# A change to a kernel

A Trainium2 kernel in raw Bass. Each change is traced through the code before it is run; then its result is given, and at the end why.

## The inputs

From the reference program:

~~~python
kernel_name = 'mk_flamingo_gated_d1_seqx_r8_a8e2fe'
~~~

The reference program's inputs, by name, type and shape:

~~~text
x: float32 [4, 256, 256]
ctx_2048: float32 [4, 256, 256]
g_xattn: float32 [1]
g_ffn: float32 [1]
L0_xattn_ln_w: float32 [256]
L0_xattn_ln_b: float32 [256]
L0_xattn_wq: float32 [2048, 256]
L0_xattn_wq_scale: float32 []
L0_xattn_q_in_scale: float32 [256]
L0_xattn_wqx: float32 [2048, 256]
L0_xattn_wqx_scale: float32 []
L0_xattn_qx_in_scale: float32 [256]
L0_xattn_wk: float32 [1024, 256]
L0_xattn_wk_scale: float32 []
L0_xattn_k_in_scale: float32 [256]
L0_xattn_wv: float32 [1024, 256]
L0_xattn_wv_scale: float32 []
L0_xattn_v_in_scale: float32 [256]
L0_xattn_w_kv_x: float32 [2048, 256]
L0_xattn_qln_w: float32 [128]
L0_xattn_qln_b: float32 [128]
L0_xattn_kln_w: float32 [128]
L0_xattn_kln_b: float32 [128]
L0_xattn_qxln_w: float32 [128]
L0_xattn_qxln_b: float32 [128]
L0_xattn_kxln_w: float32 [128]
L0_xattn_kxln_b: float32 [128]
L0_xattn_wproj: float32 [256, 4096]
L0_xattn_proj_w_scale: float32 []
L0_xattn_proj_in_scale: float32 []
L0_xattn_proj_smooth: float32 [4096]
L0_ffn_gate_w: float32 [64, 256]
L0_ffn_gate_up_proj: float32 [64, 256, 192]
L0_ffn_down_proj: float32 [64, 96, 256]
L0_ffn_shared_gate_w: float32 [192, 256]
L0_ffn_shared_up_w: float32 [192, 256]
L0_ffn_shared_down_w: float32 [256, 192]
~~~

## The kernel

This version passes the check below. Parts that the changes do not touch are left out, as marked.

~~~python
import concourse.bass as bass
from concourse import mybir
from contextlib import ExitStack
def flamingo_kernel(nc: bass.Bass, t: dict, out: bass.AP):
    F32 = mybir.dt.float32
    F32R = mybir.dt.float32r
    BF16 = mybir.dt.bfloat16
    U16 = mybir.dt.uint16
    ALU = mybir.AluOpType
    ACT = mybir.ActivationFunctionType
    AX = mybir.AxisListType
    P = 128
    NB, SEQ, H = t["x"].shape
    D = t["L0_xattn_qln_w"].shape[0]
    G = t["L0_xattn_wk"].shape[0] // D
    HPG = t["L0_xattn_wq"].shape[0] // D // G
    T = NB * SEQ
    NT = T // P
    TPB = SEQ // P
    HC = H // P
    NTYPE = 2
    EPS = 1e-5
    E, _, I2 = t["L0_ffn_gate_up_proj"].shape
    I = I2 // 2
    SI = t["L0_ffn_shared_gate_w"].shape[0]
    K = 6
    CAP = 64
    NPAIR = E // 2
    RING = 4
    XW = H + E + 2
    FP8_MAX = 448.0
    SM_SCALE = float(D) ** -0.5
    assert (NB, SEQ, H, D, G, HPG) == (4, 256, 256, 128, 8, 2)
    SCALARS = ["L0_xattn_wq_scale", "L0_xattn_wk_scale", "L0_xattn_wv_scale", "L0_xattn_wqx_scale",
# ... lines 35 to 37 left out
    with ctx:
        def sb(name, shape, dt=F32, of=attn_mem):
            return of.enter_context(nc.sbuf_tensor(name, shape, dt))
        def sem(name):
            return ctx.enter_context(nc.semaphore(name))
# ... lines 43 to 58 left out
        LNW, LNB, INS, QW, KW, SMO = 0, 2, 4, 12, 16, 20
# ... lines 60 to 93 left out
        proj_ps = attn_mem.enter_context(nc.psum_tensor("proj_ps", [P, 2, 512], F32))
        s_ps = attn_mem.enter_context(nc.psum_tensor("s_ps", [P, 2, TPB, SEQ], F32))
        pT_ps = attn_mem.enter_context(nc.psum_tensor("pT_ps", [P, 2, TPB, SEQ], F32))
        aux_ps = attn_mem.enter_context(nc.psum_tensor("aux_ps", [P, 2, 512], F32))
        attn_mem.close()
        def sm(name, shape, dt=F32):
            return sb(name, shape, dt, of=ctx)
# ... lines 101 to 137 left out
        rows_dram = nc.dram_tensor("rows_dram", [T + 1, XW], F32, kind="Internal").ap()
        out_ps = ctx.enter_context(nc.psum_tensor("out_ps", [P, NT, H], F32))
        work_ps = ctx.enter_context(nc.psum_tensor("work_ps", [P, 4, 512], F32))
# ... lines 141 to 161 left out
        aux_filled = sem("aux_filled")
# ... lines 163 to 167 left out
        smooth_ready = sem("smooth_ready")
# ... lines 169 to 231 left out
        PRO = (["vec"] + [f"h{i}" for i in range(4)] + [f"ctx{i}" for i in range(4)]
               + [f"w{i}" for i in range(4)] + ["Tq", "Tk", "Tqx"])
        NPRO = len(PRO)
        assert NPRO % 2 == 0
        def fills(first, last):
            names = []
            for b in range(NB + last):
                prev, cur, nxt = not (first and b == 0), b < NB, not (last and b >= NB - 1)
                names += [("PVx", b)] * prev
                names += [("Tq", b), ("Tk", b)] * nxt
                names += [("W0", b), ("W1", b)] * (b == 2 and not last)
                names += [("Tqx", b)] * nxt + [("OP", b)] * prev
                names += [("W2", b), ("W3", b)] * (b == 2 and not last)
                names += [("WP0", b), ("WP1", b)] * (b == 0)
                names += [("PVs", b)] * cur
            return names
        FIRST, MID, LAST = fills(True, False), fills(False, False), fills(False, True)
        assert len(FIRST) % 2 == 0 and len(MID) % 2 == 0
        class Fill:
            def __init__(self, start, half, i):
                self.bank, self.filled, self.free = i % 2, start + (i + 1), half + i // 2
                self.drained = self.free + 1
        def pro_fill(name):
            return Fill(0, 0, PRO.index(name))
        def fill(g, kind, name, b, back=0):
            skipped = len(MID) - len(FIRST)
            if kind == "first":
                if back:
                    return pro_fill(name)
                return Fill(NPRO, NPRO // 2, FIRST.index((name, b)))
            names = LAST if kind == "last" and not back else MID
            return Fill(g * len(MID) + (NPRO - skipped), g * (len(MID) // 2) + (NPRO - skipped) // 2,
                        names.index((name, b)) - back * len(MID))
        def fill_before(g, kind, name, b):
            return fill(g, kind, name, b - 1) if b > 0 else fill(g, kind, name, NB - 1, back=1)
        def wait(eng, s, value):
            if not (isinstance(value, int) and value <= 0):
                eng.wait_ge(s, value)
        def steps(g, kind):
            last = kind == "last"
            for b in range(NB + last):
                yield b, not (kind == "first" and b == 0), b < NB, not (last and b >= NB - 1)
        def pair_slots(it, kind):
            for u in range(RING + (kind == "last")):
                yield (it * RING + u, u % RING, not (kind == "first" and u == 0), u < RING,
                       not (kind == "last" and u >= RING - 1))
        NIT = NPAIR // RING
# ... lines 279 to 283 left out
        def _(sp):
            sp.dma_start(x_sb[:, :, :], t["x"].rearrange("b (n p) h -> p (b n) h", p=P)).then_inc(x_loaded, 16)
            sp.wait_ge(rows_clear, 1)
            for name, row in (("L0_xattn_ln_w", 0), ("L0_xattn_ln_b", 2), ("L0_xattn_q_in_scale", 4),
                              ("L0_xattn_k_in_scale", 6), ("L0_xattn_v_in_scale", 8),
# ... lines 289 to 292 left out
                n = t[name].shape[0] // P
                sp.dma_start(vec_rows[row:row + n, :], t[name].rearrange("(r p) -> r p", p=P)).then_inc(vec_loaded, 16)
            for i, name in enumerate(SCALARS):
                sp.dma_start(scal[:, i:i + 1], t[name].partition_broadcast(P)).then_inc(scal_loaded, 16)
            sp.dma_start(ctx_raw, t["ctx_2048"].rearrange("b (n p) h -> p (b n) h", p=P)).then_inc(ctx_loaded, 16)
            def load_w(g):
                for name, n, at, off in w_srcs:
                    sp.dma_start(w_raw[:, at:at + n, :],
                                 t[name][bass.ds(g * (n * D) + off, n * D), :].rearrange("(r p) h -> p r h", p=P)
                                 ).then_inc(w_loaded, 16)
            def load_wp(g):
                for ty in range(NTYPE):
                    sp.dma_start(wp_raw[:, :, ty, :],
                                 t["L0_xattn_wproj"][:, bass.ds(g * (HPG * D) + ty * G * HPG * D, HPG * D)]
                                 .rearrange("(o p) d -> p o d", p=P)).then_inc(wp_loaded, 16)
            def load_pair(i, u):
                sp.dma_start(w_up[:, u, :, :, :].rearrange("p e c j -> p (e c) j"),
                             t["L0_ffn_gate_up_proj"][bass.ds(i * 2, 2), :, :].rearrange("e (c p) j -> p (e c) j", p=P)
                             ).then_inc(wx_loaded[u], 16)
                sp.dma_start(w_down[:, u, :, :],
                             t["L0_ffn_down_proj"][bass.ds(i * 2, 2), :, :].rearrange("e i h -> i e h")
                             ).then_inc(wx_loaded[u], 16)
            load_w(0)
            load_wp(0)
            sp.dma_start(gate_raw[:, :], t["L0_ffn_gate_w"]).then_inc(raw_loaded, 16)
            for i, name in enumerate(("L0_ffn_shared_gate_w", "L0_ffn_shared_up_w")):
                sp.dma_start(shared_raw[:, 2 * i:2 * i + 2, :], t[name].rearrange("(a p) h -> p a h", a=2)
# ... lines 320 to 322 left out
            for u in range(RING):
                load_pair(u, u)
            sp.wait_ge(aux_filled, PRO.index("w3") + 1)
            load_w(1)
            sp.wait_ge(aux_filled, fill(0, "first", "WP1", 0).filled)
            load_wp(1)
            sp.wait_ge(aux_filled, fill(0, "first", "W3", 2).filled)
            load_w(2)
            with sp.Fori(1, G - 2) as g:
                sp.wait_ge(aux_filled, fill(g, "mid", "WP1", 0).filled)
                load_wp(g + 1)
                sp.wait_ge(aux_filled, fill(g, "mid", "W3", 2).filled)
                load_w(g + 2)
            sp.wait_ge(aux_filled, fill(G - 2, "mid", "WP1", 0).filled)
            load_wp(G - 1)
            sp.wait_ge(f_const_ready, 3)
            sp.dma_start(rows_dram[T:T + 1, :], zero_row[:, :]).then_inc(rows_stored, 16)
            sp.wait_ge(scores_ready, 1)
            sp.dma_start(rows_dram[0:T, :].rearrange("(n p) w -> p n w", p=P), xs[:, :, :]).then_inc(rows_stored, 16)
            with sp.Fori(1, NIT) as it:
                for u in range(RING):
                    sp.wait_ge(down_done, it * RING + (u - RING + 1))
                    load_pair(it * RING + u, u)
            out_v = out.rearrange("b (n p) h -> p (b n) h", p=P)
            for n in range(0, NT, 2):
                sp.wait_ge(x2_ready, n + 2)
                sp.dma_start(out_v[:, n:n + 2, :], x_sb[:, n:n + 2, :]).then_inc(out_stored, 16)
            sp.wait_ge(out_stored, 16 * (NT // 2))
        @block.gpsimd
        def _(pool):
# ... lines 353 to 364 left out
            def link(ins):
                chain[0] += 1
                ins.then_inc(pool_chain, 1)
            def rstd_of(n, i, tt):
                pool.wait_ge(ss_ready, n * 2 + (tt + 1))
                pool.sem_inc(pool_turn, 1)
                nc.gpsimd.tensor_scalar(var6[:, tt, :], ss[:, tt, :], 1.0 / D, EPS, ALU.mult, ALU.add
                                        ).then_inc(pool_chain, 1)
                pool.wait_ge(pool_chain, n * 2 + (tt + 1))
                if not (isinstance(n, int) and n == 0):
                    pool.wait_ge(qk_normed, n * 2 + (tt - 1))
                nc.gpsimd.tensor_tensor(rstd[:, tt, :], var6[:, tt, :], minus_half[:, 0:6], ALU.pow
                                        ).then_inc(rstd_ready, 1)
            def p_norm(m, r):
                pool.wait_ge(rsum_ready, m + 1)
                pool.sem_inc(pool_turn, 1)
                for st in range(TPB):
                    ins = nc.gpsimd.tensor_scalar(p_sb[:, r, st, :], p_sb[:, r, st, :], rsum[:, r, st:st + 1], 1.0,
                                                  ALU.mult, ALU.mult)
                ins.then_inc(p_ready, 1)
            def round_cat(n, par, ty):
                pool.wait_ge(magic_ready, n * 2 + (ty + 1))
                nc.gpsimd.tensor_tensor(z_bf[:, ty, :], yc_bf[:, ty, :], mg_bf[:, ty, :], ALU.add).then_inc(catq_ready, 1)
                pool.wait_ge(catq_ready, n * 4 + (2 * ty + 1))
                nc.gpsimd.tensor_tensor(catq[:, par, ty * HPG:(ty + 1) * HPG, :].rearrange("p a b -> p (a b)"),
                                        z_bf[:, ty, :], mg_bf[:, ty, :], ALU.subtract).then_inc(catq_ready, 1)
            for tt in range(TPB):
                rstd_of(0, 0, tt)
            def body(g, kind):
                for b, prev, cur, nxt in steps(g, kind):
                    n = g * NB + b
                    for k in range(4):
                        m = g * 16 + (4 * b + k)
                        if (prev or k > 0) and (cur or k == 0):
                            p_norm(m - 1, (k - 1) % 4)
                        if nxt and k < 2:
                            rstd_of(n + 1, 0, k)
                        if prev and k == 0:
                            round_cat(n - 1, (b - 1) % 2, 0)
                        if prev and k == 2:
                            round_cat(n - 1, (b - 1) % 2, 1)
            body(0, "first")
            with pool.Fori(1, G - 1) as g:
                body(g, "mid")
# ... lines 409 to 415 left out
            nc.gpsimd.iota(from_end[:, :], pattern=[[-1, T]], base=T, channel_multiplier=0,
                           allow_small_or_imprecise_dtypes=True).then_inc(f_const_ready, 1)
            nc.gpsimd.iota(iota_t[:, :], pattern=[[1, T]], base=0, channel_multiplier=0,
                           allow_small_or_imprecise_dtypes=True).then_inc(f_const_ready, 1)
            pool.wait_ge(f_const_clear, 1)
            nc.gpsimd.affine_select(out=pick[:, :, :], in_=pick[:, :, :], compare_op=ALU.not_equal, fill=1.0,
# ... lines 422 to 424 left out
            pool.wait_ge(rows_stored, 32)
            def gathers(it, first):
                if not first:
                    for u in range(RING):
# ... lines 429 to 446 left out
        def _(act):
            def evac(f, out_, func, **kw):
                return nc.scalar.activation(out_, aux_ps[:, f.bank, :], func, **kw)
            act.wait_ge(vec_ready, 1)
            for i in range(4):
                f = pro_fill(f"h{i}")
                c, half = i // 2, i % 2
                act.wait_ge(aux_filled, f.filled)
                evac(f, yT[:, c, half * 512:(half + 1) * 512], ACT.Identity,
                     scale=vec[:, LNW + c:LNW + c + 1], bias=vec[:, LNB + c:LNB + c + 1]).then_inc(aux_free[f.bank], 1)
# ... lines 457 to 461 left out
            def w_hi(i, f):
                c, x = i // 2, i % 2
                dst = wT[:, 0, c, x * 512:(x + 1) * 512]
                act.wait_ge(aux_filled, f.filled)
                src = aux_ps[:, f.bank, :]
                if x == 0:
                    nc.scalar.activation(dst[:, 0:256], src[:, 0:256], ACT.Copy, scale=wscale[:, 0, c:c + 1])
                    nc.scalar.activation(dst[:, 256:384], src[:, 256:384], ACT.Copy, scale=wscale[:, 1, c:c + 1])
                    nc.scalar.activation(dst[:, 384:512], src[:, 384:512], ACT.Copy, scale=wscale[:, 2, c:c + 1]
                                         ).then_inc(whi_ready, 1)
                else:
                    nc.scalar.activation(dst[:, 0:256], src[:, 0:256], ACT.Copy, scale=wscale[:, 3, c:c + 1])
                    nc.scalar.activation(dst[:, 256:512], src[:, 256:512], ACT.Copy).then_inc(whi_ready, 1)
# ... lines 475 to 477 left out
            def squares(n, b4, tt):
                act.wait_ge(proj_done, n * 2 + (tt + 1))
                wait(act, ss_ready, n * 2 + (tt - 1))
                pv = proj_ps[:, :, :]
                nc.scalar.activation(sq[:, tt, :].rearrange("p (a b) -> p a b", a=2), pv[:, :, 0:3 * D],
                                     ACT.Square).then_inc(sq_ready, 1)
                nc.scalar.activation(v_sb[:, b4, tt, :, :], pv[:, :, 3 * D:4 * D], ACT.Copy).then_inc(v_ready, 1)
            def evac_Tq(n, par, ty, f):
                act.wait_ge(aux_filled, f.filled)
                w = QW + 2 * ty
                nc.scalar.activation(qT[:, par, ty, :, :].rearrange("p a b -> p (a b)"), aux_ps[:, f.bank, :],
                                     ACT.Identity, scale=vec[:, w:w + 1], bias=vec[:, w + 1:w + 2]
                                     ).then_inc(aux_free[f.bank], 1)
            def evac_Tk(n, par, f):
                act.wait_ge(aux_filled, f.filled)
                for ty in range(NTYPE):
                    w = KW + 2 * ty
                    ins = nc.scalar.activation(kT[:, par, ty, :], aux_ps[:, f.bank, ty * SEQ:(ty + 1) * SEQ],
                                               ACT.Identity, scale=vec[:, w:w + 1], bias=vec[:, w + 1:w + 2])
                ins.then_inc(aux_free[f.bank], 1)
# ... lines 498 to 502 left out
            def exps(m, r):
                act.wait_ge(max_ready, m + 1)
                wait(act, pT_filled, m - 3)
                for st in range(TPB):
                    ins = nc.scalar.activation(p_sb[:, r, st, :], s_ps[:, r % 2, st, :], ACT.Exp,
                                               bias=negmax[:, r, st:st + 1],
                                               accum_out=psum_row[:, r, st:st + 1])
                ins.then_inc(exp_done, 1)
            def y_of(n, ty, f):
                act.wait_ge(aux_filled, f.filled)
                wait(act, magic_ready, n * 2 + (ty - 1))
                for h in range(HPG):
                    ins = nc.scalar.activation(y_bf[:, ty, h * SEQ:(h + 1) * SEQ],
                                               aux_ps[:, f.bank, h * SEQ:(h + 1) * SEQ], ACT.Copy,
                                               scale=smooth_g[:, 2 * ty + h:2 * ty + h + 1])
                ins.then_inc(aux_free[f.bank], 1)
            def shared_T(n):
                act.wait_ge(shared_T_filled, n + 1)
                nc.scalar.activation(s_actT[:, n % 2, :, :].rearrange("p a s -> p (a s)"),
                                     work_ps[0:SI // 2, 3, 0:2 * P], ACT.Copy).then_inc(shared_T_ready, 1)
            def body(g, kind):
                for b, prev, cur, nxt in steps(g, kind):
                    n = g * NB + b
                    if prev:
                        act.wait_ge(smooth_ready, g + (1 if b > 0 else 0))
                        y_of(n - 1, 0, fill_before(g, kind, "PVs", b))
                    if cur:
                        exps(g * 16 + 4 * b, 0)
                    if nxt:
                        squares(n + 1, (b + 1) % NB, 0)
                    if cur:
                        exps(g * 16 + (4 * b + 1), 1)
                    if nxt:
                        squares(n + 1, (b + 1) % NB, 1)
                    if prev:
                        y_of(n - 1, 1, fill(g, kind, "PVx", b))
                    if cur:
                        exps(g * 16 + (4 * b + 2), 2)
                    if nxt:
                        evac_Tq(n + 1, (b + 1) % 2, 0, fill(g, kind, "Tq", b))
                        evac_Tk(n + 1, (b + 1) % 2, fill(g, kind, "Tk", b))
                    if b == 2 and kind != "last":
                        w_hi(0, fill(g, kind, "W0", b))
                        w_hi(1, fill(g, kind, "W1", b))
                    if cur:
                        exps(g * 16 + (4 * b + 3), 3)
                    if nxt:
                        evac_Tq(n + 1, (b + 1) % 2, 1, fill(g, kind, "Tqx", b))
                    if b == 2 and kind != "last":
                        w_hi(2, fill(g, kind, "W2", b))
                        w_hi(3, fill(g, kind, "W3", b))
                    if b == 0:
                        for i in range(2):
                            f = fill(g, kind, f"WP{i}", b)
                            act.wait_ge(aux_filled, f.filled)
                            nc.scalar.activation(wpT[:, 0, 2 * i:2 * i + 2, :].rearrange("p a b -> p (a b)"),
                                                 aux_ps[:, f.bank, :], ACT.Copy).then_inc(wphi_ready, 1)
# ... lines 560 to 587 left out
            def eo_hi(i, u):
                act.wait_ge(down_done, i + 1)
                wait(act, combined, i)
                nc.scalar.activation(eo[:, 0, :], work_ps[:, 3, 0:H], ACT.Copy, scale=w_slot[:, u % 2:u % 2 + 1]
                                     ).then_inc(eo_hi_ready, 1)
            def evac_gxT(i, u):
                act.wait_ge(gxT_filled, i + 1)
                wait(act, up_done, i - 1)
                nc.scalar.activation(gxT[:, u % 2, :, :].rearrange("p c s -> p (c s)"), work_ps[:, 0, 0:HC * P],
                                     ACT.Copy).then_inc(gxT_ready, 1)
            def silus(i):
                act.wait_ge(up_done, i + 1)
                nc.scalar.activation(silu_g[:, :], work_ps[:, 1, 0:I], ACT.Silu).then_inc(silu_ready, 1)
# ... lines 601 to 614 left out
        def _(dve):
            chain = [0]
            def link(ins):
                chain[0] += 1
                ins.then_inc(dve_chain, 1)
                dve.wait_ge(dve_chain, chain[0])
# ... lines 621 to 672 left out
            def w_lo(i, f, count):
                c, x = i // 2, i % 2
                hi = wT[:, 0, c, x * 512:(x + 1) * 512].bitcast(F32)
                lo = wT[:, 1, c, x * 512:(x + 1) * 512]
                src = aux_ps[:, f.bank, :]
                dve.wait_ge(whi_ready, count)
                if x == 0:
                    for a, e, ty in ((0, 256, 0), (256, 384, 1), (384, 512, 2)):
                        ins = nc.vector.scalar_tensor_tensor(lo[:, a:e], src[:, a:e], wscale[:, ty, c:c + 1],
                                                             hi[:, a:e], ALU.mult, ALU.subtract)
                else:
                    nc.vector.scalar_tensor_tensor(lo[:, 0:256], src[:, 0:256], wscale[:, 3, c:c + 1],
                                                   hi[:, 0:256], ALU.mult, ALU.subtract)
                    ins = nc.vector.tensor_tensor(lo[:, 256:512], src[:, 256:512], hi[:, 256:512], ALU.subtract)
                ins.then_inc(aux_free[f.bank], 1)
            for i in range(4):
                w_lo(i, pro_fill(f"w{i}"), i + 1)
            def normed(n, tt):
                dve.wait_ge(sq_ready, n * 2 + (tt + 1))
                nc.vector.tensor_reduce(ss[:, tt, :], sq[:, tt, :].rearrange("p (a d) -> p a d", d=D), AX.X, ALU.add
                                        ).then_inc(ss_ready, 1)
            def scaled(n, tt, f):
                dve.wait_ge(rstd_ready, n * 2 + (tt + 1))
                dve.wait_ge(v_ready, n * 2 + (tt + 1))
                if f is not None:
                    dve.wait_ge(aux_filled, f.filled)
                nc.vector.tensor_tensor(
                    qk_tok[:, tt, :].rearrange("p (x a d) -> p x a d", x=2, d=D),
                    proj_ps[:, :, 0:3 * D].rearrange("p x (a d) -> p x a d", d=D),
                    rstd[:, tt, :].rearrange("p (x a) -> p x a", x=2).unsqueeze(3).to_broadcast([P, 2, 3, D]),
                    ALU.mult).then_inc(qk_normed, 1)
# ... lines 704 to 706 left out
            def maxes(m, r):
                dve.wait_ge(s_ready, m + 1)
                nc.vector.tensor_reduce(negmax[:, r, :], s_ps[:, r % 2, :, :], AX.X, ALU.max, negate=True
                                        ).then_inc(max_ready, 1)
            def recip(m, r):
                dve.wait_ge(exp_done, m + 1)
                nc.vector.reciprocal(rsum[:, r, :], psum_row[:, r, :]).then_inc(rsum_ready, 1)
            def evac_pT(m, r, f):
                dve.wait_ge(pT_filled, m + 1)
                if f is not None:
                    dve.wait_ge(aux_filled, f.filled)
                nc.vector.tensor_copy(pT_sb[:, r // 2, r % 2, :, :], pT_ps[:, r % 2, :, :]).then_inc(pT_ready, 1)
            def magic(n, ty, f):
                dve.wait_ge(aux_free[f.bank], f.drained)
                wait(dve, catq_ready, (n - 1) * 4 + 2 * (ty + 1))
                nc.vector.tensor_scalar(yc_bf[:, ty, :], y_bf[:, ty, :], FP8_MAX, -FP8_MAX, ALU.min, ALU.max
                                        ).then_inc(round_chain, 1)
                dve.wait_ge(round_chain, n * 4 + (2 * ty + 1))
                nc.vector.tensor_scalar(ex_bf[:, ty, :].bitcast(U16), yc_bf[:, ty, :].bitcast(U16), 0x7F80, None,
                                        ALU.bitwise_and).then_inc(round_chain, 1)
                dve.wait_ge(round_chain, n * 4 + (2 * ty + 2))
                nc.vector.tensor_scalar(mg_bf[:, ty, :], ex_bf[:, ty, :], 2.0 ** -6, 24.0, ALU.max, ALU.mult
                                        ).then_inc(magic_ready, 1)
            def add_acc(b, f):
                dve.wait_ge(aux_filled, f.filled)
                dst = acc[:, TPB * b:TPB * (b + 1), :].rearrange("p a b -> p (a b)")
                nc.vector.tensor_tensor(dst, aux_ps[:, f.bank, :], dst, ALU.add
                                        ).then_inc(aux_free[f.bank], 1)
            def body(g, kind):
                for b, prev, cur, nxt in steps(g, kind):
                    n = g * NB + b
                    for k in range(4):
                        m = g * 16 + (4 * b + k)
                        if cur:
                            maxes(m, k)
                        if (prev or k > 0) and (cur or k == 0):
                            recip(m - 1, (k - 1) % 4)
                        if nxt and k < 2:
                            normed(n + 1, k)
                        if (prev or k > 1) and (cur or k <= 1):
                            n_used = n - 1 if k < 2 else n
                            f = None
                            if not (isinstance(n_used, int) and n_used == 0):
                                f = fill_before(g, kind, "PVx" if k < 2 else "PVs", b)
                            evac_pT(m - 2, (k - 2) % 4, f)
                        if prev and k == 0:
                            magic(n - 1, 0, fill_before(g, kind, "PVs", b))
                        if nxt and k < 2:
                            f = fill_before(g, kind, "Tqx", b)
                            scaled(n + 1, k, f)
                        if prev and k == 2:
                            magic(n - 1, 1, fill(g, kind, "PVx", b))
                        if b == 0 and k == 2:
                            for ty in range(NTYPE):
                                ins = nc.vector.tensor_copy(smooth_g[:, 2 * ty:2 * ty + 2],
                                                            rvec[:, bass.ds(g * HPG + (SMO + ty * G * HPG), HPG)])
                            ins.then_inc(smooth_ready, 1)
                        if k == 3 and prev:
                            add_acc((b - 1) % NB, fill(g, kind, "OP", b))
                        if b == 2 and kind != "last" and k >= 2:
                            for i in (2 * k - 4, 2 * k - 3):
                                w_lo(i, fill(g, kind, f"W{i}", b), g * 4 + (4 + i + 1))
                        if b == 0 and k == 3:
                            for i in range(2):
                                f = fill(g, kind, f"WP{i}", b)
                                dve.wait_ge(wphi_ready, g * 2 + (i + 1))
                                blk = slice(2 * i, 2 * i + 2)
                                nc.vector.tensor_tensor(wpT[:, 1, blk, :].rearrange("p a b -> p (a b)"),
                                                        aux_ps[:, f.bank, :],
                                                        wpT[:, 0, blk, :].rearrange("p a b -> p (a b)").bitcast(F32),
                                                        ALU.subtract).then_inc(aux_free[f.bank], 1)
# ... lines 778 to 818 left out
            link(ins)
            nc.vector.tensor_scalar(mask[:, :, :], marked[:, :, 0:E], -2.0, None, ALU.is_equal).then_inc(mask_ready, 1)
            def shared_mult(n):
                dve.wait_ge(shared_silu_ready, n + 1)
                wait(dve, shared_T_filled, n - 1)
                nc.vector.tensor_tensor(s_act[:, n % 2, :], work_ps[:, 1 + n % 2, SI:2 * SI], sg_act[:, n % 2, :],
                                        ALU.mult).then_inc(shared_act_ready, 1)
# ... lines 826 to 853 left out
            def eo_lo(i, u):
                dve.wait_ge(eo_hi_ready, i + 1)
                nc.vector.scalar_tensor_tensor(eo[:, 1, :], work_ps[:, 3, 0:H], w_slot[:, u % 2:u % 2 + 1],
                                               eo[:, 0, :].bitcast(F32), ALU.mult, ALU.subtract).then_inc(eo_ready, 1)
            def build_onehot(i, u):
                wait(dve, combined, i - 1)
                nc.vector.tensor_scalar(onehot[:, u % 2, :], iota_t[:, :], tok_slot[:, bass.ds(i, 1)], None,
                                        ALU.is_equal).then_inc(onehot_ready, 1)
            def gated(i):
                dve.wait_ge(silu_ready, i + 1)
                wait(dve, hidT_filled, i)
                nc.vector.tensor_tensor(hid[:, :], work_ps[:, 1, I:2 * I], silu_g[:, :], ALU.mult
                                        ).then_inc(hid_ready, 1)
            def evac_hidT(i):
                dve.wait_ge(hidT_filled, i + 1)
                wait(dve, down_done, i)
                nc.vector.tensor_copy(hidT[:, :], work_ps[0:I, 2, 0:P]).then_inc(hidT_ready, 1)
# ... lines 871 to 889 left out
        def _(pe):
# ... lines 891 to 906 left out
            def fill_w(i, f):
                c, x = i // 2, i % 2
                wait(pe, aux_free[f.bank], f.free)
                for j in range(4):
                    blk = w_raw[:, 4 * x + j, c * P:(c + 1) * P]
                    dst = aux_ps[:, f.bank, j * P:(j + 1) * P]
                    if j < 3:
                        ins = nc.tensor.matmul(dst, blk, center[:, :], start=True, stop=True)
                    else:
                        ins = nc.tensor.transpose(dst, blk, ident[:, :])
                ins.then_inc(aux_filled, 1)
# ... lines 918 to 920 left out
            def project(n, b4, tt):
                wait(pe, qk_normed, n * 2 + tt)
                wait(pe, v_ready, n * 2 + tt)
                tok = slice(b4 * SEQ + tt * P, b4 * SEQ + (tt + 1) * P)
                for ty, bank, at, width in ((0, 0, 0, 256), (1, 0, 256, 128), (2, 0, 384, 128), (3, 1, 0, 256)):
                    dst = proj_ps[:, bank, at:at + width]
                    for c in range(HC):
                        for part in range(2):
                            nc.tensor.matmul(dst, xq[:, ty, c, tok], wT[:, part, c, bank * 512 + at:bank * 512 + at + width],
                                             start=(c == 0 and part == 0), stop=(c == HC - 1 and part == 1))
                terms = [(c, a, w) for c in range(HC) for a, w in ((0, 0), (0, 1), (1, 0))]
                for i, (c, a, w) in enumerate(terms):
                    ins = nc.tensor.matmul(proj_ps[:, 1, 256:512], ctxT[:, a, c, tok], wT[:, w, c, 768:1024],
                                           start=(i == 0), stop=(i == len(terms) - 1))
                ins.then_inc(proj_done, 1)
            def fill_T(which, f):
                pe_free(f)
                at = {"Tq": (0, 1), "Tk": (2, 5), "Tqx": (3, 4)}[which]
                for a, blk in enumerate(at):
                    for tt in range(TPB):
                        ins = nc.tensor.transpose(aux_ps[:, f.bank, a * SEQ + tt * P:a * SEQ + (tt + 1) * P],
                                                  qk_tok[:, tt, blk * D:(blk + 1) * D], ident[:, :])
                ins.then_inc(aux_filled, 1)
            def pe_free(f):
                wait(pe, aux_free[f.bank], f.free)
# ... lines 946 to 952 left out
            for which in ("Tq", "Tk", "Tqx"):
                fill_T(which, pro_fill(which))
            def scores(g, kind, b, k):
                m = g * 16 + (4 * b + k)
                ty, h, par = k // 2, k % 2, b % 2
                wait(pe, exp_done, m - 1)
                for st in range(TPB):
                    ins = nc.tensor.matmul(s_ps[:, k % 2, st, :], qT[:, par, ty, h, st * P:(st + 1) * P],
                                           kT[:, par, ty, :], start=True, stop=True)
                ins.then_inc(s_ready, 1)
            def fill_pT(m, r):
                pe.wait_ge(p_ready, m + 1)
                wait(pe, pT_ready, m - 1)
                for tt in range(TPB):
                    for st in range(TPB):
                        ins = nc.tensor.transpose(pT_ps[:, r % 2, tt, st * P:(st + 1) * P],
                                                  p_sb[:, r, st, tt * P:(tt + 1) * P], ident[:, :])
                ins.then_inc(pT_filled, 1)
            def fill_pv(n, b4, ty, f):
                pe_free(f)
                pe.wait_ge(pT_ready, n * 4 + 2 * (ty + 1))
                for tt in range(TPB):
                    ins = nc.tensor.matmul(aux_ps[:, f.bank, :], v_sb[:, b4, tt, ty, :], pT_sb[:, ty, :, tt, :],
                                           start=(tt == 0), stop=(tt == TPB - 1))
                ins.then_inc(aux_filled, 1)
            def fill_op(n, par, f):
                pe_free(f)
                pe.wait_ge(catq_ready, n * 4 + 4)
                for tt in range(TPB):
                    for blk in range(NTYPE * HPG):
                        for part in range(2):
                            ins = nc.tensor.matmul(aux_ps[:, f.bank, tt * H:(tt + 1) * H],
                                                   catq[:, par, blk, tt * P:(tt + 1) * P], wpT[:, part, blk, :],
                                                   start=(blk == 0 and part == 0),
                                                   stop=(blk == NTYPE * HPG - 1 and part == 1))
                ins.then_inc(aux_filled, 1)
            def fill_wp(i, f):
                pe_free(f)
                for h in range(HPG):
                    for o in range(2):
                        ins = nc.tensor.transpose(aux_ps[:, f.bank, h * H + o * P:h * H + (o + 1) * P],
                                                  wp_raw[:, o, i, h * D:(h + 1) * D], ident[:, :])
                ins.then_inc(aux_filled, 1)
            def body(g, kind):
                for b, prev, cur, nxt in steps(g, kind):
                    n = g * NB + b
                    m = g * 16 + 4 * b
                    if cur:
                        wait_T(g, kind, b)
                        scores(g, kind, b, 0)
                    if nxt:
                        if b == NB - 1:
                            wait_W(g, kind)
                        project(n + 1, (b + 1) % NB, 0)
                    if prev:
                        fill_pT(m - 1, 3)
                    if cur:
                        scores(g, kind, b, 1)
                    if nxt:
                        project(n + 1, (b + 1) % NB, 1)
                    if prev:
                        fill_pv(n - 1, (b - 1) % NB, 1, fill(g, kind, "PVx", b))
                    if cur:
                        fill_pT(m, 0)
                    if cur:
                        scores(g, kind, b, 2)
                    if nxt:
                        pe.wait_ge(qk_normed, n * 2 + 4)
                        fill_T("Tq", fill(g, kind, "Tq", b))
                        fill_T("Tk", fill(g, kind, "Tk", b))
                    if b == 2 and kind != "last":
                        pe.wait_ge(w_loaded, g * 96 + 192)
                        fill_w(0, fill(g, kind, "W0", b))
                        fill_w(1, fill(g, kind, "W1", b))
                    if cur:
                        fill_pT(m + 1, 1)
                    if cur:
                        scores(g, kind, b, 3)
                    if nxt:
                        fill_T("Tqx", fill(g, kind, "Tqx", b))
                    if prev:
                        if b == 1:
                            wait_WP(g, kind)
                        fill_op(n - 1, (b - 1) % 2, fill(g, kind, "OP", b))
                    if b == 2 and kind != "last":
                        fill_w(2, fill(g, kind, "W2", b))
                        fill_w(3, fill(g, kind, "W3", b))
                    if b == 0:
                        pe.wait_ge(wp_loaded, g * 32 + 32)
                        for i in range(2):
                            fill_wp(i, fill(g, kind, f"WP{i}", b))
                    if cur:
                        fill_pv(n, b, 0, fill(g, kind, "PVs", b))
                    if cur:
                        fill_pT(m + 2, 2)
            def wait_T(g, kind, b):
                for name in ("Tq", "Tk", "Tqx"):
                    f = fill_before(g, kind, name, b)
                    pe.wait_ge(aux_free[f.bank], f.drained)
            def wait_W(g, kind):
                for name in ("W2", "W3"):
                    f = fill(g, kind, name, 2)
                    pe.wait_ge(aux_free[f.bank], f.drained)
            def wait_WP(g, kind):
                for name in ("WP0", "WP1"):
                    f = fill(g, kind, name, 0)
                    pe.wait_ge(aux_free[f.bank], f.drained)
            body(0, "first")
            with pe.Fori(1, G - 1) as g:
# ... lines 1062 to 1091 left out
            def shared_up(n):
                wait(pe, shared_act_ready, n - 1)
                for c in range(HC):
                    ins = nc.tensor.matmul(work_ps[:, 1 + n % 2, 0:2 * SI], hxT[:, c, n * P:(n + 1) * P],
                                           sguT[:, c, :], start=(c == 0), stop=(c == HC - 1))
                ins.then_inc(shared_up_done, 1)
            def shared_transpose(n):
                pe.wait_ge(shared_act_ready, n + 1)
                wait(pe, shared_T_ready, n)
                for a in range(2):
                    ins = nc.tensor.transpose(work_ps[0:SI // 2, 3, a * P:(a + 1) * P],
                                              s_act[:, n % 2, a * (SI // 2):(a + 1) * (SI // 2)], ident[:, :])
                ins.then_inc(shared_T_filled, 1)
            def shared_down(n):
                pe.wait_ge(shared_T_ready, n + 1)
                for a in range(2):
                    nc.tensor.matmul(out_ps[:, n, :], s_actT[:, n % 2, a, :], sdT[:, a, :],
                                     start=(a == 0 and n % 2 == 0), stop=False, skip_group_check=True)
# ... lines 1110 to 1128 left out
            def transpose_gx(it, i, u):
                pe.wait_ge(gx_loaded[u], it * 16 + 16)
                wait(pe, gxT_ready, i)
                for c in range(HC):
                    ins = nc.tensor.transpose(work_ps[:, 0, c * P:(c + 1) * P], gx[:, u, c * P:(c + 1) * P], ident[:, :])
                ins.then_inc(gxT_filled, 1)
# ... lines 1135 to 1151 left out
            def transpose_hid(i):
                pe.wait_ge(hid_ready, i + 1)
                wait(pe, hidT_ready, i)
                nc.tensor.transpose(work_ps[0:I, 2, 0:P], hid[:, :], ident[:, :]).then_inc(hidT_filled, 1)
# ... lines 1156 to 1184 left out
_OUT = (4, 256, 256)
def kernel(**inputs):
# ... lines 1187 to 1192 left out
    for name in sorted(inputs):
# ... lines 1194 to 1197 left out
        args[name] = nc.dram_tensor(f"in_{name}", a.shape, _mybir.dt.from_np(a.dtype), kind="ExternalInput").ap()
    out = nc.dram_tensor("out_0", _OUT, _mybir.dt.float32, kind="ExternalOutput").ap()
# ... lines 1200 to 1203 left out
~~~

## The check

Each version is built for the chip and then run in the instruction-level simulator with its race detector on. The run must end, and the outputs must be finite and agree with the reference within bounds. A version can fail by a data race, a semaphore race, a deadlock, NaN or inf, wrong values, a read of memory that it has not written, or a refusal by the build. The simulator fills memory that was never written with NaN and refuses most reads of bytes that still belong to an earlier tile.

## Change 1, to the kernel above

~~~diff
--- before.py
+++ after.py
@@ -233,19 +233,23 @@
                + [f"w{i}" for i in range(4)] + ["Tq", "Tk", "Tqx"])
         NPRO = len(PRO)
         assert NPRO % 2 == 0
-        def fills(first, last):
+        def steps(kind):
+            first, last = kind == "first", kind == "last"
+            for b in range(NB + 2 * last):
+                yield (b, not (first and b == 0) and not b == NB + 1, not (first and b <= 1), b < NB,
+                       not (last and b >= NB - 1))
+        def fills(kind):
             names = []
-            for b in range(NB + last):
-                prev, cur, nxt = not (first and b == 0), b < NB, not (last and b >= NB - 1)
-                names += [("PVx", b)] * prev
-                names += [("Tq", b), ("Tk", b)] * nxt
-                names += [("W0", b), ("W1", b)] * (b == 2 and not last)
-                names += [("Tqx", b)] * nxt + [("OP", b)] * prev
-                names += [("W2", b), ("W3", b)] * (b == 2 and not last)
-                names += [("WP0", b), ("WP1", b)] * (b == 0)
-                names += [("PVs", b)] * cur
+            for b, p1, p2, cur, nxt in steps(kind):
+                names += [("PVs", b)] * p1
+                names += [("OP", b)] * p2 + [("Tq", b)] * nxt
+                names += [("W0", b), ("W1", b)] * (b == 2 and kind != "last")
+                names += [("Tk", b), ("Tqx", b)] * nxt
+                names += [("W2", b), ("W3", b)] * (b == 2 and kind != "last")
+                names += [("WP0", b), ("WP1", b)] * (b == 1)
+                names += [("PVx", b)] * p1
             return names
-        FIRST, MID, LAST = fills(True, False), fills(False, False), fills(False, True)
+        FIRST, MID, LAST = fills("first"), fills("mid"), fills("last")
         assert len(FIRST) % 2 == 0 and len(MID) % 2 == 0
         class Fill:
             def __init__(self, start, half, i):
@@ -267,10 +271,6 @@
         def wait(eng, s, value):
             if not (isinstance(value, int) and value <= 0):
                 eng.wait_ge(s, value)
-        def steps(g, kind):
-            last = kind == "last"
-            for b in range(NB + last):
-                yield b, not (kind == "first" and b == 0), b < NB, not (last and b >= NB - 1)
         def pair_slots(it, kind):
             for u in range(RING + (kind == "last")):
                 yield (it * RING + u, u % RING, not (kind == "first" and u == 0), u < RING,
@@ -324,16 +324,16 @@
                 load_pair(u, u)
             sp.wait_ge(aux_filled, PRO.index("w3") + 1)
             load_w(1)
-            sp.wait_ge(aux_filled, fill(0, "first", "WP1", 0).filled)
+            sp.wait_ge(aux_filled, fill(0, "first", "WP1", 1).filled)
             load_wp(1)
             sp.wait_ge(aux_filled, fill(0, "first", "W3", 2).filled)
             load_w(2)
             with sp.Fori(1, G - 2) as g:
-                sp.wait_ge(aux_filled, fill(g, "mid", "WP1", 0).filled)
+                sp.wait_ge(aux_filled, fill(g, "mid", "WP1", 1).filled)
                 load_wp(g + 1)
                 sp.wait_ge(aux_filled, fill(g, "mid", "W3", 2).filled)
                 load_w(g + 2)
-            sp.wait_ge(aux_filled, fill(G - 2, "mid", "WP1", 0).filled)
+            sp.wait_ge(aux_filled, fill(G - 2, "mid", "WP1", 1).filled)
             load_wp(G - 1)
             sp.wait_ge(f_const_ready, 3)
             sp.dma_start(rows_dram[T:T + 1, :], zero_row[:, :]).then_inc(rows_stored, 16)
@@ -391,18 +391,18 @@
             for tt in range(TPB):
                 rstd_of(0, 0, tt)
             def body(g, kind):
-                for b, prev, cur, nxt in steps(g, kind):
+                for b, p1, p2, cur, nxt in steps(kind):
                     n = g * NB + b
                     for k in range(4):
                         m = g * 16 + (4 * b + k)
-                        if (prev or k > 0) and (cur or k == 0):
+                        if cur if k > 0 else p1:
                             p_norm(m - 1, (k - 1) % 4)
                         if nxt and k < 2:
                             rstd_of(n + 1, 0, k)
-                        if prev and k == 0:
+                        if p2 and k == 0:
+                            round_cat(n - 2, b % 2, 1)
+                        if p1 and k == 2:
                             round_cat(n - 1, (b - 1) % 2, 0)
-                        if prev and k == 2:
-                            round_cat(n - 1, (b - 1) % 2, 1)
             body(0, "first")
             with pool.Fori(1, G - 1) as g:
                 body(g, "mid")
@@ -521,29 +521,31 @@
                 nc.scalar.activation(s_actT[:, n % 2, :, :].rearrange("p a s -> p (a s)"),
                                      work_ps[0:SI // 2, 3, 0:2 * P], ACT.Copy).then_inc(shared_T_ready, 1)
             def body(g, kind):
-                for b, prev, cur, nxt in steps(g, kind):
+                for b, p1, p2, cur, nxt in steps(kind):
                     n = g * NB + b
-                    if prev:
-                        act.wait_ge(smooth_ready, g + (1 if b > 0 else 0))
-                        y_of(n - 1, 0, fill_before(g, kind, "PVs", b))
+                    if p2:
+                        act.wait_ge(smooth_ready, g + (1 if b > 1 else 0))
+                        y_of(n - 2, 1, fill_before(g, kind, "PVx", b))
                     if cur:
                         exps(g * 16 + 4 * b, 0)
                     if nxt:
                         squares(n + 1, (b + 1) % NB, 0)
+                    if p1:
+                        act.wait_ge(smooth_ready, g + (1 if b > 0 else 0))
+                        y_of(n - 1, 0, fill(g, kind, "PVs", b))
                     if cur:
                         exps(g * 16 + (4 * b + 1), 1)
                     if nxt:
                         squares(n + 1, (b + 1) % NB, 1)
-                    if prev:
-                        y_of(n - 1, 1, fill(g, kind, "PVx", b))
                     if cur:
                         exps(g * 16 + (4 * b + 2), 2)
                     if nxt:
                         evac_Tq(n + 1, (b + 1) % 2, 0, fill(g, kind, "Tq", b))
-                        evac_Tk(n + 1, (b + 1) % 2, fill(g, kind, "Tk", b))
                     if b == 2 and kind != "last":
                         w_hi(0, fill(g, kind, "W0", b))
                         w_hi(1, fill(g, kind, "W1", b))
+                    if nxt:
+                        evac_Tk(n + 1, (b + 1) % 2, fill(g, kind, "Tk", b))
                     if cur:
                         exps(g * 16 + (4 * b + 3), 3)
                     if nxt:
@@ -551,7 +553,7 @@
                     if b == 2 and kind != "last":
                         w_hi(2, fill(g, kind, "W2", b))
                         w_hi(3, fill(g, kind, "W3", b))
-                    if b == 0:
+                    if b == 1:
                         for i in range(2):
                             f = fill(g, kind, f"WP{i}", b)
                             act.wait_ge(aux_filled, f.filled)
@@ -733,40 +735,37 @@
                 nc.vector.tensor_tensor(dst, aux_ps[:, f.bank, :], dst, ALU.add
                                         ).then_inc(aux_free[f.bank], 1)
             def body(g, kind):
-                for b, prev, cur, nxt in steps(g, kind):
+                for b, p1, p2, cur, nxt in steps(kind):
                     n = g * NB + b
                     for k in range(4):
                         m = g * 16 + (4 * b + k)
                         if cur:
                             maxes(m, k)
-                        if (prev or k > 0) and (cur or k == 0):
+                        if cur if k > 0 else p1:
                             recip(m - 1, (k - 1) % 4)
                         if nxt and k < 2:
                             normed(n + 1, k)
-                        if (prev or k > 1) and (cur or k <= 1):
-                            n_used = n - 1 if k < 2 else n
-                            f = None
-                            if not (isinstance(n_used, int) and n_used == 0):
-                                f = fill_before(g, kind, "PVx" if k < 2 else "PVs", b)
-                            evac_pT(m - 2, (k - 2) % 4, f)
-                        if prev and k == 0:
-                            magic(n - 1, 0, fill_before(g, kind, "PVs", b))
-                        if nxt and k < 2:
-                            f = fill_before(g, kind, "Tqx", b)
-                            scaled(n + 1, k, f)
-                        if prev and k == 2:
-                            magic(n - 1, 1, fill(g, kind, "PVx", b))
-                        if b == 0 and k == 2:
+                        if p2 and k == 0:
+                            magic(n - 2, 1, fill_before(g, kind, "PVx", b))
+                        if b == 1 and k == 0:
                             for ty in range(NTYPE):
                                 ins = nc.vector.tensor_copy(smooth_g[:, 2 * ty:2 * ty + 2],
                                                             rvec[:, bass.ds(g * HPG + (SMO + ty * G * HPG), HPG)])
                             ins.then_inc(smooth_ready, 1)
-                        if k == 3 and prev:
-                            add_acc((b - 1) % NB, fill(g, kind, "OP", b))
+                        if k < 2 and p1:
+                            evac_pT(m - 2, k + 2, fill_before(g, kind, "PVx", b) if p2 else None)
+                        if k >= 2 and cur:
+                            evac_pT(m - 2, k - 2, fill(g, kind, "PVs", b) if p1 else None)
+                        if nxt and k < 2:
+                            scaled(n + 1, k, fill_before(g, kind, "Tqx", b))
+                        if p2 and k == 2:
+                            add_acc((b - 2) % NB, fill(g, kind, "OP", b))
                         if b == 2 and kind != "last" and k >= 2:
                             for i in (2 * k - 4, 2 * k - 3):
                                 w_lo(i, fill(g, kind, f"W{i}", b), g * 4 + (4 + i + 1))
-                        if b == 0 and k == 3:
+                        if p1 and k == 2:
+                            magic(n - 1, 0, fill(g, kind, "PVs", b))
+                        if b == 1 and k == 3:
                             for i in range(2):
                                 f = fill(g, kind, f"WP{i}", b)
                                 dve.wait_ge(wphi_ready, g * 2 + (i + 1))
@@ -994,59 +993,59 @@
                                                   wp_raw[:, o, i, h * D:(h + 1) * D], ident[:, :])
                 ins.then_inc(aux_filled, 1)
             def body(g, kind):
-                for b, prev, cur, nxt in steps(g, kind):
+                for b, p1, p2, cur, nxt in steps(kind):
                     n = g * NB + b
                     m = g * 16 + 4 * b
                     if cur:
-                        wait_T(g, kind, b)
+                        wait_T(g, kind, b, ("Tq", "Tk"))
                         scores(g, kind, b, 0)
+                    if p1:
+                        fill_pT(m - 2, 2)
                     if nxt:
                         if b == NB - 1:
                             wait_W(g, kind)
                         project(n + 1, (b + 1) % NB, 0)
-                    if prev:
+                    if cur:
+                        scores(g, kind, b, 1)
+                    if p1:
+                        fill_pv(n - 1, (b - 1) % NB, 0, fill(g, kind, "PVs", b))
                         fill_pT(m - 1, 3)
-                    if cur:
-                        scores(g, kind, b, 1)
                     if nxt:
                         project(n + 1, (b + 1) % NB, 1)
-                    if prev:
-                        fill_pv(n - 1, (b - 1) % NB, 1, fill(g, kind, "PVx", b))
-                    if cur:
+                    if cur:
+                        wait_T(g, kind, b, ("Tqx",))
+                        scores(g, kind, b, 2)
                         fill_pT(m, 0)
-                    if cur:
-                        scores(g, kind, b, 2)
+                    if p2:
+                        if b == 2:
+                            wait_WP(g, kind)
+                        fill_op(n - 2, b % 2, fill(g, kind, "OP", b))
                     if nxt:
                         pe.wait_ge(qk_normed, n * 2 + 4)
                         fill_T("Tq", fill(g, kind, "Tq", b))
-                        fill_T("Tk", fill(g, kind, "Tk", b))
                     if b == 2 and kind != "last":
                         pe.wait_ge(w_loaded, g * 96 + 192)
                         fill_w(0, fill(g, kind, "W0", b))
                         fill_w(1, fill(g, kind, "W1", b))
-                    if cur:
-                        fill_pT(m + 1, 1)
+                    if nxt:
+                        fill_T("Tk", fill(g, kind, "Tk", b))
                     if cur:
                         scores(g, kind, b, 3)
                     if nxt:
                         fill_T("Tqx", fill(g, kind, "Tqx", b))
-                    if prev:
-                        if b == 1:
-                            wait_WP(g, kind)
-                        fill_op(n - 1, (b - 1) % 2, fill(g, kind, "OP", b))
+                    if cur:
+                        fill_pT(m + 1, 1)
                     if b == 2 and kind != "last":
                         fill_w(2, fill(g, kind, "W2", b))
                         fill_w(3, fill(g, kind, "W3", b))
-                    if b == 0:
+                    if b == 1:
                         pe.wait_ge(wp_loaded, g * 32 + 32)
                         for i in range(2):
                             fill_wp(i, fill(g, kind, f"WP{i}", b))
-                    if cur:
-                        fill_pv(n, b, 0, fill(g, kind, "PVs", b))
-                    if cur:
-                        fill_pT(m + 2, 2)
-            def wait_T(g, kind, b):
-                for name in ("Tq", "Tk", "Tqx"):
+                    if p1:
+                        fill_pv(n - 1, (b - 1) % NB, 1, fill(g, kind, "PVx", b))
+            def wait_T(g, kind, b, names):
+                for name in names:
                     f = fill_before(g, kind, name, b)
                     pe.wait_ge(aux_free[f.bank], f.drained)
             def wait_W(g, kind):
@@ -1055,7 +1054,7 @@
                     pe.wait_ge(aux_free[f.bank], f.drained)
             def wait_WP(g, kind):
                 for name in ("WP0", "WP1"):
-                    f = fill(g, kind, name, 0)
+                    f = fill(g, kind, name, 1)
                     pe.wait_ge(aux_free[f.bank], f.drained)
             body(0, "first")
             with pe.Fori(1, G - 1) as g:
~~~

### Trace

1. Hunks in order.
- `steps(kind)` yields (b, p1, p2, cur, nxt), and the last kind has two tail trips. `fills(kind)` gives a new order of aux_ps fills.
- The old `steps` goes.
- SP: the WP1 waits name b=1. This touches wp_raw and aux_filled.
- Pool: `round_cat(n-2,…,1)` at k=0 and `round_cat(n-1,…,0)` at k=2. This touches catq.
- ACT: y_of placement, Tk after W0/W1, WP at b==1.
- DVE: magic, smooth_g, evac_pT waits, add_acc, WP low part.
- PE: fill_pT, fill_pv and fill_op delayed, `wait_T` split, WP at b==1.
- `wait_WP` names b=1.

2. Fill numbers. FIRST: b0 has 3 (Tq Tk Tqx). b1 has 7 (PVs3 Tq4 Tk5 Tqx6 WP0 7 WP1 8 PVx9). b2 has 10 (PVs10 OP11 Tq12 W0 13 W1 14 Tk15 Tqx16 W2 17 W3 18 PVx19). b3 has 6. The sum is 26. MID is 6+8+10+6=30. Both are even, so both asserts hold. `skipped`=4. For g=1 mid the start is 30+12=42=16+26, and half is 15+6=21=42/2. `back=1` from mid g=1 lands in FIRST b3, whose six names equal MID b3, so the index matches. LAST is 6+8+6+3+3+1=27.

3. Does PE issue in the list's order? PE does PVs, OP, Tq, W0/W1, Tk, Tqx, W2/W3, WP (b==1), PVx. The list has PVs; OP, Tq; W0, W1; Tk, Tqx; W2, W3; WP; PVx. They agree. Each fill waits for `f.free`, so the mixed ACT and DVE increments of one `aux_free` bank are ordered through PE.

4. pT_sb. At k<2, `evac_pT(m - 2, k + 2, …)` writes type 1 of n-1. Its last reader is fill_pv of n-2 type 1, which is PVx of step b-1, and `fill_before(g, kind, "PVx", b)` names that. At first b=1, p2 is false and n-1=0, so no reader exists. At k>=2 type 0 of n is written. The reader is PVs at step b (n-1), named by `fill(g, kind, "PVs", b)`. At first b=0 there is none. Closed.

5. p_sb and pT_ps. PE calls fill_pT for m-2, m-1, m, m+1, in sequence over steps. p_norm(m-2) runs in step b-1 at k=3, and p_norm(m-1) at k=0. `wait(act, pT_filled, m - 3)` for exps r=2 needs fill_pT(m-2), issued right after scores 0 of the same step. For r=3 it needs fill_pT(m-1), issued before scores 2. Neither waits on a later item.

6. catq. Pool's order is (0,0) at b1, (0,1) at b2 k0, (1,0) at b2 k2, so `catq_ready` values n*4+1..4 arrive in order. Does writing type 0 of n-1 overwrite the half that fill_op(n-3) reads? round_cat(n-1,0) waits for magic(n-1,0). That follows add_acc of steps b-1 and b on DVE, each of which waited for its OP fill. fill_op(n-3) is therefore finished. `fill_op(n - 2, b % 2, …)` waits `catq_ready` >= (n-2)*4+4, its own value.

7. y_bf and magic. ACT's order is (n-2,1), (n-1,0), the same as DVE's, so `magic_ready` and `round_chain` values match n*2 and n*4. y_of(n,ty) waits n*2+ty-1, which is magic(n-1,ty). Each magic waits for the drained count of its own fill: PVx of b-1, or PVs of b.

8. smooth_g. It is written at b==1, k==0, after `magic(n - 2, 1, …)`, which waited until y_of(n-2,1), the old group's last reader, drained. Readers: y_of(n-2,1) belongs to the new group only from b=2 (`1 if b > 1`), and y_of(n-1,0) from b=1 (`1 if b > 0`). Could the wait at b=1 deadlock? DVE needs maxes(m), recip(m-1), normed(n+1,0) and that magic first. All depend on ACT work before y_of(n-1,0). It closes.

9. wpT and wp_raw. At b=1 OP still uses the old group's weights (n-2 is old b3). The WP fills follow that OP on PE, and ACT writes wpT after `aux_filled` for WP0; the Trainium skill states that matmuls complete in program order. The first OP of the new group, at b=2, sits behind `wait_WP` with `fill(g, kind, name, 1)`. SP reloads wp_raw after WP1 at b=1. `wp_loaded` of g*32+32 still matches.

10. wT, qk_tok, qT/kT and v_sb. W fills follow both projects of b=2, and `wait_W` precedes the project at b=3. W2 and W3 sit on opposite banks (17, 18), so both are covered. Tqx remains the last qk_tok reader, and scaled waits for the prior Tqx. The overwritten qT/kT parity was read by scores of step b-1, earlier on PE. v_sb slot (b+1)%4 was last read by fill_pv(n-3) at step b-2. `y_of(n - 2, 1, …)` on ACT waited for PVx of b-1, later than that. At first b=3, p2 is true, so slot 0 is protected.

11. Does the bank ring deadlock at b=2? Tk15 needs W0 13 drained, so DVE k=2 must reach w_lo(0). Before it come maxes on scores 2, evac_pT(m,0) on fill_pT(m,0), and add_acc on OP11, all issued before Tk. w_lo needs w_hi. ACT does Tq, W0, W1, then Tk, so w_hi does not wait on Tk. Tqx16 needs W1, which also closes. PVx19 needs W2 17 drained by k=3, which depends on scores 3 and fill_pT(m+1,1), both earlier. At b=1 PVx9 needs WP0 7 drained at DVE k=3. Its needs are the same, plus the ACT copy after Tqx. At other b, Tk needs OP drained, which add_acc does at k=2.

12. Could PE stall before OP? project(n+1,1) waits qk_normed 2n+3, which is scaled(n+1,0) at k=0. That needs evac_pT(m-2) (fill_pT(m-2) is issued already) and the rstd from Pool at k=0, placed before round_cat. fill_pT(m,0) needs recip(m) at DVE k=1 and evac m-2. Everything it needs lies earlier.

13. Tail. b=4: PE does fill_pT r=2, PVs, fill_pT r=3, OP(n-2), PVx. DVE does recip, magic, two evacs, add_acc(2), magic(n-1,0). b=5: y_of(n-2,1) on PVx b=4, magic, round_cat, OP26, add_acc slot 3. OP26 needs OP24 drained, which was done at b=4 k=2. With p1 false at b=5 no stray p_norm or recip is issued. Every image gets one add per group.

14. The code right after the last attention body on ACT, DVE and PE is left out, and so is any wait there that names an OP fill. The printed lines show no fault, and nothing is guessed.

15. Forecast: the rotation by half a step is carried consistently through lists, waits and parities. The riskiest access is the type-0 catq write of n-1 against fill_op of the same parity. It is closed by `dve.wait_ge(aux_filled, f.filled)` in add_acc ahead of magic. A small risk stays with the unseen hand-over to the next phase. A pass is expected.

Verdict before the run: it passes the check (chance of passing: 85 in 100).

### Result

The version passed the check.

## Why change 1 passed

A near version deadlocked:

~~~text
DeadlockException: Deadlock detected!
simulate(): machine quiescent with 21 timeline(s) still parked — deadlock:
  core 0 I-1034: parked on SemWait { wait: SyncWait { sync_type: semaphore, id: 121, ant_name: Some("aux_filled"), wait_mode: sem_ge_imm, wait_value: Some(26), wait_reg: None }, receive_overhead_ns: 8 }
  core 0 I-106: parked on SemWait { wait: SyncWait { sync_type: semaphore, id: 121, ant_name: Some("aux_filled"), wait_mode: sem_ge_imm, wait_value: Some(26), wait_reg: None }, receive_overhead_ns: 0 }
[cut]
~~~

From that version to this one:

~~~diff
--- before.py
+++ after.py
@@ -245,7 +245,8 @@
                 names += [("OP", b)] * p2 + [("Tq", b)] * nxt
                 names += [("W0", b), ("W1", b)] * (b == 2 and kind != "last")
-                names += [("Tk", b), ("Tqx", b)] * nxt + [("PVx", b)] * p1
+                names += [("Tk", b), ("Tqx", b)] * nxt
                 names += [("W2", b), ("W3", b)] * (b == 2 and kind != "last")
                 names += [("WP0", b), ("WP1", b)] * (b == 1)
+                names += [("PVx", b)] * p1
             return names
         FIRST, MID, LAST = fills("first"), fills("mid"), fills("last")
@@ -1035,6 +1036,4 @@
                     if cur:
                         fill_pT(m + 1, 1)
-                    if p1:
-                        fill_pv(n - 1, (b - 1) % NB, 1, fill(g, kind, "PVx", b))
                     if b == 2 and kind != "last":
                         fill_w(2, fill(g, kind, "W2", b))
@@ -1044,4 +1043,6 @@
                         for i in range(2):
                             fill_wp(i, fill(g, kind, f"WP{i}", b))
+                    if p1:
+                        fill_pv(n - 1, (b - 1) % NB, 1, fill(g, kind, "PVx", b))
             def wait_T(g, kind, b, names):
                 for name in names:
~~~

The fragile place is where `("PVx", b)` stands among the fills. Its drain is deferred: `y_of(n - 2, 1, fill_before(g, kind, "PVx", b))` runs on ACT at the start of the next step. No fill that ACT must consume in the current step may therefore need that bank back. Here `names += [("PVx", b)] * p1` closes the step, with `fill_pv` placed last on PE. In FIRST, PVx has index 9, and the next fill of bank 1 is OP at 11, in step 2, after that `y_of`.

The near version had PVx 7, WP0 8, WP1 9. Both 7 and 9 use bank 1, so `fill_wp(1, …)` waits in `pe_free` for PVx's drain. ACT, still in `if b == 1:`, waits for WP1 before it can reach `y_of`, so the two wait on each other. WP1's `filled` is 16 + 9 + 1 = 26, the value in the message. I-1034 and I-106 are likely two of the waits on WP1 (ACT's copy and SP's wait before `load_wp(1)`); the message does not name their engines. W3 19 behind PVx 17 at b=2 would close the same loop (not run).

The deciding rule comes from the code: two aux_ps banks filled in list order, each refill waiting on `f.free`. The message confirms it.

On a chip. No chip run of this version is shown, and a pass in the simulator leaves that open.

The trace in hindsight. The forecast was right. Step 11 came nearest: it walked the bank ring with correct indices and showed what PVx9 and PVx19 wait for. It never asked who waits for PVx, which drains one step later; that is the point the near version breaks.

Step 11 is false in "At other b, Tk needs OP drained". In FIRST b=1 the bank mate of Tk5 is PVs3, drained by `y_of(n - 1, 0, …)`, and in FIRST b=0 it is the prologue's Tqx. The verdict is unaffected.

Step 14 rested on left-out lines; the run settles that hand-over in the simulator.

To carry over. When fills of a two-bank ring are reordered and one fill's drain is moved to the next step, check that the fill two places later is not one the draining engine must consume before it reaches that drain.
